# A change to a kernel

A Trainium2 kernel in Tile for eight cores. Each change is traced through the code before it is run; then its result is given, and at the end why.

## The kernel

This version passes the check below.

~~~python
import numpy as np
import ml_dtypes
from concourse import mybir, bass
BF = mybir.dt.bfloat16
F32 = mybir.dt.float32
I32 = mybir.dt.int32
U32 = mybir.dt.uint32
AF = mybir.ActivationFunctionType
ALU = mybir.AluOpType
AX = mybir.AxisListType
EPS = 1e-5
NEG = -1e30
SHIFT = 56.5
SCALE = 1.0 / np.sqrt(8.0)
N_FIRST = 8
def input_shard_spec():
    return {"L0_attn_x": (("core_a", "core_b", "hbm"), None, None)}
def _consts():
    bf = ml_dtypes.bfloat16
    parts = {}
    parts["ident"] = np.eye(128)
    th = 1.0 / 10000.0 ** (np.arange(4) / 4.0)
    fr = np.outer(np.arange(256), th)
    d = np.arange(128) % 8
    parts["cos"] = np.cos(fr)[:, d % 4].T
    parts["sin"] = np.sin(fr)[:, d % 4].T * np.where(d < 4, -1.0, 1.0)[:, None]
    p = np.arange(128)
    parts["headm"] = ((p[:, None] // 8) % 4 == np.arange(4)[None, :]).astype(np.float64)
    q = np.arange(32)[:, None]
    k = np.arange(64)[None, :]
    m = np.where((k > q) & (k <= q + 32), -SHIFT, NEG)
    parts["mask"] = np.tile(m, (4, 1))
    parts["mask0"] = np.tile(np.where(k < 32, NEG, 0.0) + 0.0 * q, (4, 1))
    parts["iota"] = np.tile(np.arange(8)[None, :], (128, 1))
    off = {}
    cols = []
    c = 0
    for n, v in parts.items():
        off[n] = (c, c + v.shape[1])
        c += v.shape[1]
        cols.append(v)
    return np.concatenate(cols, 1).astype(bf), off
def kernel(tc, ins, outs):
    nc = tc.nc
    out = outs[0]
    I = {k.split("_", 1)[1]: v[tuple(slice(None) for _ in v.shape)] for k, v in ins.items()}
    x_d = I["attn_x"].rearrange("b t d -> (b t) d")
    cdata, off = _consts()
    NCOL = cdata.shape[1]
    cst_d = nc.inline_tensor(cdata, name="consts")
    nosync = mybir.DependencyInfo(mybir.DependencyClass.NoSync, mybir.DependencyReason.DATA)
    def after(later, earlier, why):
        tc.add_manual_dep(later.ins, earlier.ins.name, nosync, reason=why)
    with tc.sbuf_pool(name="one", bufs=1) as one, tc.sbuf_pool(name="rot", bufs=3) as rot, \
            tc.psum_pool(name="pp", bufs=7) as pp, tc.psum_pool(name="py", bufs=1) as py, \
            tc.tile_pool(name="dram", bufs=1, space=bass.MemoryType.DRAM) as dram:
        def P(shape, dt=F32, name="p"):
            return pp.tile(shape, dt, name=name, tag="p")
        nc.scalar.preload_act_table_set("natural_log_exp_and_others")
        x = one.tile([128, 4, 128], BF, name="x")
        nc.sync.dma_start(out=x[:].rearrange("p (b t) d -> p b (t d)", b=2), in_=x_d.rearrange("(b p t) d -> p b (t d)", b=2, t=2))
        vA = one.tile([4, 128], BF, name="vA")
        vB = one.tile([7, 128], BF, name="vB")
        gw = one.tile([8, 128], BF, name="gw")
        def row(eng, dst, src):
            eng.dma_start(out=dst, in_=src.unsqueeze(0))
        cst = one.tile([128, NCOL], BF, name="cst")
        nc.sync.dma_start(out=cst[:], in_=cst_d[:, :])
        C = {n: cst[:, a:b] for n, (a, b) in off.items()}
        ident = C["ident"]
        wq = one.tile([128, 128], BF, name="wq")
        wkv = one.tile([128, 2, 32], BF, name="wkv")
        w1T = one.tile([128, 1, 3584], BF, name="w1T")
        w3T = one.tile([128, 1, 3584], BF, name="w3T")
        w2T = one.tile([128, 28, 128], BF, name="w2T")
        w2n = one.tile([128, 3584], BF, name="w2n")
        wo = one.tile([128, 128], BF, name="wo")
        bob = one.tile([128, 128], BF, name="bob")
        bfb = one.tile([128, 128], BF, name="bfb")
        wf1 = one.tile([128, 512], BF, name="wf1")
        wf2 = one.tile([128, 4, 128], BF, name="wf2")
        nc.sync.dma_start(out=wq[:], in_=I["attn_Wq"][:, :])
        nc.gpsimd.dma_start(out=wkv[:, 0], in_=I["attn_Wk"][:, :])
        row(nc.scalar, vA[0:1, :], I["attn_g1"])
        row(nc.scalar, vA[1:2, :], I["attn_b1"])
        row(nc.scalar, vA[2:3, :], I["attn_bq"])
        s_ = I["attn_bk"].rearrange("(o g r d) -> o g r d", o=1, g=4, r=1, d=8).to_broadcast([1, 4, 4, 8])
        nc.gpsimd.dma_start(out=vA[3:4, :].rearrange("o (g r d) -> o g r d", g=4, r=4), in_=s_)
        V = dict(bf1=0, g2=4, b2=5, bv=6)
        nc.gpsimd.dma_start(out=gw[:], in_=I["ffn_gate_w"][:, :])
        nc.sync.dma_start_transpose(out=w1T[:], in_=I["ffn_w1"].rearrange("e f h -> (e f) h"))
        nc.gpsimd.dma_start(out=wkv[:, 1], in_=I["attn_Wv"][:, :])
        nc.gpsimd.dma_start(out=vB[0:4, :], in_=I["attn_bf1"].rearrange("(r c) -> r c", r=4))
        row(nc.gpsimd, vB[4:5, :], I["attn_g2"])
        row(nc.gpsimd, vB[5:6, :], I["attn_b2"])
        nc.gpsimd.dma_start(out=vB[6:7, :].rearrange("o (j d) -> o j d", j=4),
                            in_=I["attn_bv"].rearrange("(o j d) -> o j d", o=1, j=1).to_broadcast([1, 4, 32]))
        nc.sync.dma_start_transpose(out=w3T[:], in_=I["ffn_w3"].rearrange("e f h -> (e f) h"))
        nc.sync.dma_start(out=w2n[:].rearrange("h (e f) -> h e f", e=8), in_=I["ffn_w2"].rearrange("e h f -> h e f"))
        nc.sync.dma_start_transpose(out=w2T[:], in_=w2n[:])
        for j in range(4):
            nc.gpsimd.dma_start(out=wo[32 * j:32 * j + 32, :],
                                in_=I["attn_Wo"].rearrange("(g j d) o -> j g d o", g=4, j=4)[j])
        nc.gpsimd.dma_start(out=bob[:], in_=I["attn_bo"].partition_broadcast(128))
        nc.gpsimd.dma_start(out=bfb[:], in_=I["attn_bf2"].partition_broadcast(128))
        nc.gpsimd.dma_start(out=wf1[:], in_=I["attn_Wf1"][:, :])
        nc.gpsimd.dma_start(out=wf2[:], in_=I["attn_Wf2"].rearrange("(c p) d -> p c d", p=128))
        hT = one.tile([128, 2, 288], BF, name="hT")
        kr = one.tile([128, 2, 288], BF, name="kr")
        vbd = one.tile([128, 32, 2, 9], BF, name="vbd")
        zer = one.tile([128, 128], BF, name="zer")
        onesq = one.tile([128, 128], BF, name="onesq")
        nc.vector.memset(hT[:, :, 0:32], 0.0)
        nc.vector.memset(kr[:, :, 0:32], 0.0)
        nc.vector.memset(vbd[:], 0.0)
        nc.vector.memset(vbd[0:64, :, 0, 8], 1.0)
        nc.vector.memset(vbd[64:128, :, 1, 8], 1.0)
        nc.vector.memset(zer[:], 0.0)
        nc.vector.memset(onesq[:], 1.0)
        def rsqrt(y, v, n, iters):
            t_ = rot.tile([128, n], F32, name="nw%d" % n)
            u_ = rot.tile([128, n], I32, name="nu%d" % n)
            nc.vector.tensor_scalar(out=u_[:], in0=v.bitcast(I32), scalar1=1, scalar2=None, op0=ALU.logical_shift_right)
            nc.vector.tensor_scalar(out=y.bitcast(I32), in0=u_[:], scalar1=-1.0, scalar2=float(0x5F3759DF), op0=ALU.mult, op1=ALU.add)
            for _ in range(iters):
                nc.vector.tensor_tensor(out=t_[:], in0=y, in1=y, op=ALU.mult)
                nc.vector.scalar_tensor_tensor(out=t_[:], in0=t_[:], scalar=-0.5, in1=v, op0=ALU.mult, op1=ALU.mult)
                nc.vector.scalar_tensor_tensor(out=y, in0=t_[:], scalar=1.5, in1=y, op0=ALU.add, op1=ALU.mult)
        st = one.tile([128, 4, 6], F32, name="st")
        mv = one.tile([128, 4, 2], F32, name="mv")
        for t in range(4):
            nc.vector.bn_stats(out=st[:, t], in_=x[:, t])
        for t in range(4):
            nc.vector.bn_aggr(out=mv[:, t], in_=st[:, t])
        mu, var = mv[:, :, 0:1], mv[:, :, 1:2]
        vv = one.tile([128, 8], F32, name="vv")
        rr1 = one.tile([128, 8], F32, name="rr1")
        nc.vector.tensor_scalar(out=vv[:, 0:4], in0=var.squeeze(2), scalar1=EPS, scalar2=None, op0=ALU.add)
        nc.vector.tensor_scalar(out=vv[:, 4:8], in0=var.squeeze(2), scalar1=1.0 + EPS, scalar2=EPS * EPS, op0=ALU.mult, op1=ALU.add)
        lnv = one.tile([128, 8], F32, name="lnv")
        nc.scalar.activation(out=lnv[:], in_=vv[:], func=AF.Ln)
        nc.scalar.activation(out=rr1[:], in_=lnv[:], func=AF.Exp, scale=-0.5)
        r1, r3 = rr1[:, 0:4], rr1[:, 4:8]
        hz = one.tile([128, 4, 128], BF, name="hz")
        for t in range(4):
            nc.vector.tensor_scalar(out=hz[:, t], in0=x[:, t], scalar1=mu[:, t], scalar2=r3[:, t:t + 1],
                                    op0=ALU.subtract, op1=ALU.mult)
        nmr = one.tile([128, 4], F32, name="nmr")
        nc.vector.scalar_tensor_tensor(out=nmr[:], in0=mu.squeeze(2), scalar=-1.0, in1=r1, op0=ALU.mult, op1=ALU.mult)
        def swapped(eng, dst, src, n):
            s = src.rearrange("p (h s d) -> p h s d", h=n, s=2)
            t = dst.rearrange("p (h s d) -> p h s d", h=n, s=2)
            cp = eng.copy if eng is nc.scalar else eng.tensor_copy
            cp(out=t[:, :, 0, :], in_=s[:, :, 1, :])
            cp(out=t[:, :, 1, :], in_=s[:, :, 0, :])
        def transpose4(src, name):
            t_ = P([128, 4, 128], BF, name=name)
            for t in range(4):
                nc.tensor.transpose(t_[:, t], src[:, t], ident)
            return t_
        xp = transpose4(x, "xp")
        xT = one.tile([128, 512], BF, name="xT")
        nc.scalar.copy(out=xT[:], in_=xp[:])
        vAs = one.tile([4, 128], BF, name="vAs")
        swapped(nc.vector, vAs[:], vA[:], 16)
        colp = P([128, 2, 4], BF, name="colp")
        nc.tensor.transpose(colp[:, 0], vA[:], ident[0:4, 0:4])
        nc.tensor.transpose(colp[:, 1], vAs[:], ident[0:4, 0:4])
        cA = one.tile([128, 2, 4], F32, name="cA")
        nc.scalar.copy(out=cA[:], in_=colp[:])
        wkr = one.tile([128, 128], BF, name="wkr")
        nc.scalar.copy(
            out=wkr[:].rearrange("p (g r d) -> p g r d", g=4, r=4),
            in_=wkv[:, 0, :].rearrange("p (g r d) -> p g r d", g=4, r=1).to_broadcast([128, 4, 4, 8]))
        wqs = one.tile([128, 128], BF, name="wqs")
        swapped(nc.vector, wqs[:], wq[:], 16)
        wks = one.tile([128, 128], BF, name="wks")
        swapped(nc.scalar, wks[:], wkr[:], 16)
        headm = one.tile([128, 4], F32, name="headm")
        nc.vector.tensor_copy(out=headm[:], in_=C["headm"])
        hps = []
        for b in range(2):
            hp = P([128, 2, 128], BF, name="hp")
            for t in range(2):
                nc.tensor.transpose(hp[:, t], hz[:, 2 * b + t], ident)
            hps.append(hp)
        hTt = hT[:, :, 32:].rearrange("c b (p t) -> c b t p", t=2)
        nc.vector.tensor_scalar(out=hTt[:, 0], in0=hps[0][:], scalar1=cA[:, 0, 0:1], scalar2=cA[:, 0, 1:2],
                                op0=ALU.mult, op1=ALU.add)
        nc.scalar.activation(out=hTt[:, 1], in_=hps[1][:], func=AF.Identity, scale=cA[:, 0, 0:1], bias=cA[:, 0, 1:2])
        qbd = one.tile([128, 4, 2, 256], BF, name="qbd")
        def project(b):
            qr = rot.tile([128, 256], BF, name="qr")
            for (wa, wb, nm, dst) in ((wkr, wks, 3, kr[:, b, 32:]), (wq, wqs, 2, qr[:])):
                pp_ = P([128, 2, 256], name="pab")
                nc.tensor.matmul(pp_[:, 1], wb[:], hT[:, b, 32:], start=True, stop=True)
                nc.tensor.matmul(pp_[:, 0], wa[:], hT[:, b, 32:], start=True, stop=True)
                ta = rot.tile([128, 256], BF, name="ta")
                tb = rot.tile([128, 256], BF, name="tb")
                tc_ = rot.tile([128, 256], BF, name="tc")
                nc.scalar.activation(out=tb[:], in_=pp_[:, 1], func=AF.Identity, bias=cA[:, 1, nm:nm + 1])
                nc.vector.scalar_tensor_tensor(out=ta[:], in0=pp_[:, 0], scalar=cA[:, 0, nm:nm + 1], in1=C["cos"], op0=ALU.add, op1=ALU.mult)
                nc.vector.tensor_tensor(out=tc_[:], in0=tb[:], in1=C["sin"], op=ALU.mult)
                nc.vector.tensor_tensor(out=dst, in0=ta[:], in1=tc_[:], op=ALU.add)
            for j in range(4):
                if j < 2:
                    nc.vector.tensor_scalar(out=qbd[:, j, b], in0=qr[:], scalar1=headm[:, j:j + 1], scalar2=None, op0=ALU.mult)
                else:
                    nc.scalar.activation(out=qbd[:, j, b], in_=qr[:], func=AF.Copy, scale=headm[:, j:j + 1])
        def values(b):
            vp = P([128, 4, 32], name="vp")
            for a in range(4):
                for half in range(2):
                    i = a + 4 * half
                    nc.tensor.matmul(vp[64 * half:64 * half + 64, a], hT[:, b, 32 * i:32 * i + 64], wkv[:, 1],
                                     start=True, stop=True)
            for half in range(2):
                rws = slice(64 * half, 64 * half + 64)
                nc.scalar.copy(out=vbd[rws, 16 * b:16 * b + 16, half, 0:8],
                               in_=vp[rws].rearrange("p a (g d) -> p (a g) d", g=4))
        last_exp = []
        def scores(b):
            banks = [P([128, 4, 128], name="sps") for _ in range(4)]
            def each(fn):
                for half in range(2):
                    for g in range(4):
                        fn(g, half, slice(32 * g, 32 * g + 32), banks[g][64 * half:64 * half + 64])
            def eye(g):
                return ident[32 * g:32 * g + 32, 32 * g:32 * g + 32].unsqueeze(1)
            each(lambda g, half, rws, o: nc.tensor.matmul(
                o, C["mask"][rws, :], eye(g).to_broadcast([32, 16, 32]), start=True, stop=False))
            for g in range(4):
                nc.tensor.matmul(banks[g][0:64, 0], C["mask0"][32 * g:32 * g + 32, :], eye(g).to_broadcast([32, 4, 32]),
                                 start=False, stop=False)
            for a in range(4):
                each(lambda g, half, rws, o: nc.tensor.matmul(
                    o[:, a], kr[rws, b, 32 * (a + 4 * half):32 * (a + 4 * half) + 64],
                    qbd[rws, :, b, 32 * (a + 4 * half):32 * (a + 4 * half) + 32], start=False, stop=(a == 3)))
            return banks
        def probs(banks):
            pt = []
            for g in range(4):
                p_ = rot.tile([128, 512], BF, name="pt", bufs=8)
                last_exp.append(nc.scalar.activation(out=p_[:], in_=banks[g][:], func=AF.Exp, scale=SCALE))
                pt.append(p_)
            return pt
        rz = one.tile([128, 2, 32], F32, name="rz")
        def attend(b, pt):
            O = P([128, 2, 4, 4, 9], name="O")
            for g in range(4):
                for a in range(4):
                    nc.tensor.matmul(O[:, :, a, g, :], pt[g][:, a * 128:a * 128 + 128], vbd[:, (b * 4 + a) * 4 + g],
                                     start=True, stop=True)
            Of = O[:].rearrange("p h a g e -> p (h a g) e")
            nc.vector.reciprocal(out=rz[:, b], in_=Of[:, :, 8])
            on = rot.tile([128, 32, 8], BF, name="on")
            nc.vector.tensor_tensor(out=on[:], in0=Of[:, :, 0:8], in1=rz[:, b].unsqueeze(2).to_broadcast([128, 32, 8]), op=ALU.mult)
            OTp = P([128, 8, 32], name="OTp")
            onf = on[:].rearrange("p n d -> p (n d)")
            for ha in range(8):
                for j in range(4):
                    nc.tensor.matmul(OTp[32 * j:32 * j + 32, ha], onf[:, 32 * ha:32 * ha + 32], ident[:, 32 * j:32 * j + 32],
                                     start=True, stop=True, tile_position=(0, 32 * j))
            OT = rot.tile([128, 256], BF, name="OT")
            nc.scalar.activation(out=OT[:], in_=OTp[:].rearrange("p n q -> p (n q)"), func=AF.Identity, bias=vcol("bv"))
            return OT
        gwp = P([128, 8], BF, name="gwp")
        nc.tensor.transpose(gwp[:], gw[:], ident[0:8, 0:8])
        gateT = one.tile([128, 8], BF, name="gateT")
        nc.vector.tensor_copy(out=gateT[:], in_=gwp[:])
        sp = P([128, 5, 8], name="sp")
        for t in range(4):
            nc.tensor.matmul(sp[:, t], xT[:, 128 * t:128 * t + 128], gateT[:], start=True, stop=True)
        nc.tensor.matmul(sp[:, 4], onesq[:], gateT[:], start=True, stop=True)
        s = one.tile([128, 4, 8], F32, name="s")
        s0 = one.tile([128, 4, 8], F32, name="s0")
        nc.vector.tensor_tensor(out=s0[:], in0=sp[:, 4:5].to_broadcast([128, 4, 8]), in1=nmr[:].unsqueeze(2).to_broadcast([128, 4, 8]), op=ALU.mult)
        nc.vector.tensor_tensor(out=s[:], in0=sp[:, 0:4], in1=r1.unsqueeze(2).to_broadcast([128, 4, 8]), op=ALU.mult)
        nc.vector.tensor_tensor(out=s[:], in0=s[:], in1=s0[:], op=ALU.add)
        m8 = one.tile([128, 4, 8], F32, name="m8")
        i8 = one.tile([128, 4, 8], U32, name="i8")
        for t in range(4):
            nc.vector.max(out=m8[:, t], in_=s[:, t])
        for t in range(4):
            nc.vector.max_index(out=i8[:, t], in_max=m8[:, t], in_values=s[:, t])
        idf = one.tile([128, 2, 4], F32, name="idf")
        nc.vector.tensor_copy(out=idf[:], in_=i8[:, :, 0:2].rearrange("p t w -> p w t"))
        iota = C["iota"].unsqueeze(1).unsqueeze(1).to_broadcast([128, 2, 4, 8])
        dd = one.tile([128, 2, 4, 8], F32, name="dd")
        ff = one.tile([128, 2, 4, 8], F32, name="ff")
        oh = one.tile([128, 2, 4, 8], F32, name="oh")
        ns = one.tile([128, 4, 8], F32, name="ns")
        tw = m8[:, :, 0:2].rearrange("p t w -> p w t").unsqueeze(3).to_broadcast([128, 2, 4, 8])
        sb = s[:].unsqueeze(1).to_broadcast([128, 2, 4, 8])
        nsb = ns[:].unsqueeze(1).to_broadcast([128, 2, 4, 8])
        nc.vector.tensor_scalar(out=ns[:], in0=s[:], scalar1=-1.0, scalar2=None, op0=ALU.mult)
        nc.vector.tensor_tensor(out=dd[:], in0=sb, in1=tw, op=ALU.subtract)
        nc.vector.tensor_tensor(out=ff[:], in0=nsb, in1=tw, op=ALU.max)
        nc.vector.tensor_tensor(out=oh[:], in0=iota, in1=idf[:].unsqueeze(3).to_broadcast([128, 2, 4, 8]), op=ALU.is_equal)
        ddc = one.tile([128, 2, 4, 8], F32, name="ddc")
        nc.vector.tensor_scalar(out=ddc[:], in0=dd[:], scalar1=0.0, scalar2=None, op0=ALU.min)
        nc.vector.scalar_tensor_tensor(out=ff[:], in0=ff[:], scalar=0.02, in1=dd[:], op0=ALU.mult, op1=ALU.add)
        ee = one.tile([128, 2, 4, 8], F32, name="ee")
        last_exp.append(nc.scalar.activation(out=ee[:], in_=ddc[:], func=AF.Exp))
        nk = one.tile([128, 4, 8], F32, name="nk")
        nc.vector.tensor_scalar(out=nk[:], in0=oh[:, 0], scalar1=-1.0, scalar2=1.0, op0=ALU.mult, op1=ALU.add)
        nc.vector.scalar_tensor_tensor(out=ee[:], in0=ff[:], scalar=0.0, in1=ee[:], op0=ALU.is_ge, op1=ALU.mult)
        nc.vector.tensor_tensor(out=ee[:, 1], in0=ee[:, 1], in1=nk[:], op=ALU.mult)
        sm = one.tile([128, 2, 4], F32, name="sm")
        nc.vector.tensor_reduce(out=sm[:], in_=ee[:], axis=AX.X, op=ALU.add)
        nc.vector.reciprocal(out=sm[:], in_=sm[:])
        nc.vector.tensor_tensor(out=oh[:], in0=oh[:], in1=sm[:].unsqueeze(3).to_broadcast([128, 2, 4, 8]), op=ALU.mult)
        gg = one.tile([128, 32], BF, name="gg")
        nc.vector.tensor_tensor(out=gg[:].rearrange("p (t e) -> p t e", t=4), in0=oh[:, 0], in1=oh[:, 1], op=ALU.add)
        xg = one.tile([128, 8, 512], BF, name="xg")
        def scaled(e):
            gb = P([128, 4, 128], name="gb")
            for t in range(4):
                nc.tensor.matmul(gb[:, t], gg[:, 8 * t + e:8 * t + e + 1].to_broadcast([128, 128]), ident, start=True, stop=True)
            nc.vector.tensor_tensor(out=xg[:, e], in0=gb[:].rearrange("p t n -> p (t n)"), in1=xnT[:], op=ALU.mult)
        project(0)
        banks0 = scores(0)
        values(0)
        pt0 = probs(banks0)
        project(1)
        banks1 = scores(1)
        values(1)
        pt1 = probs(banks1)
        colb = P([128, 7], BF, name="colb")
        nc.tensor.transpose(colb[:], vB[:], ident[0:7, 0:7])
        cB = one.tile([128, 7], F32, name="cB")
        nc.vector.tensor_copy(out=cB[:], in_=colb[:])
        def vcol(n, i=0):
            return cB[:, V[n] + i:V[n] + i + 1]
        xhi = one.tile([128, 4, 128], BF, name="xhi")
        for t in range(4):
            nc.scalar.activation(out=xhi[:, t], in_=x[:, t], func=AF.Identity, scale=r1[:, t:t + 1], bias=nmr[:, t:t + 1])
        xhp = transpose4(xhi, "xhp")
        xnT = one.tile([128, 512], BF, name="xnT")
        nc.scalar.copy(out=xnT[:], in_=xhp[:])
        xn = one.tile([128, 4, 128], F32, name="xn")
        for t in range(4):
            nc.gpsimd.tensor_scalar(out=xn[:, t], in0=x[:, t], scalar1=mu[:, t], scalar2=r1[:, t:t + 1],
                                    op0=ALU.subtract, op1=ALU.mult)
        nc.gpsimd.tensor_tensor(out=xn[:], in0=xn[:], in1=bob[:].unsqueeze(1).to_broadcast([128, 4, 128]), op=ALU.add)
        xb2 = one.tile([128, 4, 128], F32, name="xb2")
        pool_late = nc.gpsimd.tensor_tensor(out=xb2[:], in0=x[:], in1=bfb[:].unsqueeze(1).to_broadcast([128, 4, 128]), op=ALU.add)
        gel = one.tile([128, 4, 2, 256], BF, name="gel")
        res = one.tile([128, 4, 128], F32, name="res")
        gelus = []
        def norm2(b, OT):
            x1 = rot.tile([128, 2, 128], F32, name="x1")
            z2 = rot.tile([128, 2, 128], BF, name="z2")
            st2 = rot.tile([128, 2, 6], F32, name="st2")
            mv2 = rot.tile([128, 2, 2], F32, name="mv2")
            v2 = rot.tile([128, 2], F32, name="v2")
            rr = rot.tile([128, 2], F32, name="rr")
            wps = P([128, 2, 128], name="wps")
            OTt = OT[:].rearrange("c (p t) -> c t p", t=2)
            for t in range(2):
                nc.tensor.matmul(wps[:, t], OTt[:, t], wo[:], start=True, stop=True)
            nc.vector.tensor_tensor(out=x1[:], in0=wps[:], in1=xn[:, 2 * b:2 * b + 2], op=ALU.add)
            for t in range(2):
                nc.vector.bn_stats(out=st2[:, t], in_=x1[:, t])
            for t in range(2):
                nc.vector.bn_aggr(out=mv2[:, t], in_=st2[:, t])
            nc.vector.tensor_scalar(out=v2[:], in0=mv2[:, :, 1], scalar1=EPS, scalar2=None, op0=ALU.add)
            rsqrt(rr[:], v2[:], 2, 2)
            for t in range(2):
                nc.vector.tensor_scalar(out=z2[:, t], in0=x1[:, t], scalar1=mv2[:, t, 0:1], scalar2=rr[:, t:t + 1],
                                        op0=ALU.subtract, op1=ALU.mult)
            nc.gpsimd.tensor_tensor(out=res[:, 2 * b:2 * b + 2], in0=x1[:], in1=xb2[:, 2 * b:2 * b + 2], op=ALU.add)
            return z2
        def norm2_t(z2):
            z2p = P([128, 2, 128], BF, name="z2p")
            for t in range(2):
                nc.tensor.transpose(z2p[:, t], z2[:, t], ident)
            h2T = rot.tile([128, 256], BF, name="h2T")
            nc.vector.tensor_scalar(out=h2T[:], in0=z2p[:].rearrange("p t n -> p (t n)"), scalar1=vcol("g2"), scalar2=vcol("b2"),
                                    op0=ALU.mult, op1=ALU.add)
            return h2T
        def ffn1(b, h2T):
            for cc in range(2):
                fp = P([128, 2, 256], name="fp")
                for k in range(2):
                    c = cc * 2 + k
                    nc.tensor.matmul(fp[:, k], wf1[:, c * 128:c * 128 + 128], h2T[:], start=True, stop=True)
                    gelus.append(nc.scalar.activation(out=gel[:, c, b], in_=fp[:, k], func=AF.Gelu, bias=vcol("bf1", c)))
        y = py.tile([128, 4, 128], F32, name="y", tag="y")
        nc.tensor.matmul(y[:], zer[:], xnT[:], start=True, stop=False)
        def ffn2(b):
            for t in range(2):
                for c in range(4):
                    nc.tensor.matmul(y[:, 2 * b + t], gel[:, c, b, t * 128:t * 128 + 128], wf2[:, c], start=False, stop=False)
        silus = []
        its = []
        def expert_in(c):
            h1 = P([128, 512], name="h1")
            h3 = P([128, 512], name="h3")
            nc.tensor.matmul(h1[:], w1T[:, 0, c * 128:c * 128 + 128], xnT[:], start=True, stop=True)
            e0, e1 = (c * 128) // 448, (c * 128 + 127) // 448
            if e0 == e1:
                nc.tensor.matmul(h3[:], w3T[:, 0, c * 128:c * 128 + 128], xg[:, e0], start=True, stop=True)
            else:
                nc.tensor.matmul(h3[0:64], w3T[:, 0, c * 128:c * 128 + 64], xg[:, e0], start=True, stop=True)
                nc.tensor.matmul(h3[64:128], w3T[:, 0, c * 128 + 64:c * 128 + 128], xg[:, e1], start=True, stop=True)
            sl = rot.tile([128, 512], BF, name="sl", bufs=4)
            silus.append(nc.scalar.activation(out=sl[:], in_=h1[:], func=AF.Silu))
            it = rot.tile([128, 512], BF, name="it", bufs=12)
            nc.vector.tensor_tensor(out=it[:], in0=h3[:], in1=sl[:], op=ALU.mult)
            its.append(it)
        def expert_out(c):
            for t in range(4):
                nc.tensor.matmul(y[:, t], its[c][:, t * 128:t * 128 + 128], w2T[:, c], start=False, stop=(c == 27 and t == 3))
        z20 = norm2(0, attend(0, pt0))
        scaled(0)
        scaled(1)
        expert_in(0)
        z21 = norm2(1, attend(1, pt1))
        for c in range(1, 4):
            expert_in(c)
        scaled(2)
        h2T0 = norm2_t(z20)
        for c in range(4, 6):
            expert_in(c)
        h2T1 = norm2_t(z21)
        for c in range(6, N_FIRST):
            expert_in(c)
        ffn1(0, h2T0)
        ffn1(1, h2T1)
        for c in range(N_FIRST):
            expert_out(c)
        scaled(3)
        for c in range(N_FIRST, N_FIRST + 2):
            expert_in(c)
        ffn2(0)
        ffn2(1)
        nxt = 4
        for c in range(N_FIRST + 2, 28):
            if nxt < 8 and (c + 3) * 128 + 127 >= nxt * 448:
                scaled(nxt)
                nxt += 1
            expert_in(c)
            expert_out(c - 2)
        expert_out(26)
        expert_out(27)
        for i, si in enumerate(silus):
            for e_ in last_exp:
                after(si, e_, "act table order")
            if i >= N_FIRST:
                for g_ in gelus:
                    after(si, g_, "act table order")
        for g_ in gelus:
            after(g_, silus[N_FIRST - 1], "act table order")
        mine = one.tile([128, 4, 128], BF, name="mine")
        nc.vector.tensor_tensor(out=mine[:], in0=y[:], in1=res[:], op=ALU.add)
        every = one.tile([128, 8, 2, 256], BF, name="every")
        with tc.collective(replica_groups=[list(range(8))], shared_outs=[every[:]], sems=1) as cc:
            for sg in cc.barrier_signals:
                tc.add_manual_dep(sg, pool_late.ins.name, nosync, reason="pool order")
            (recv,) = cc.sems
            cc.remote_dma_broadcast_einops(every[:].rearrange("p r b n -> p r (b n)"), mine[:].rearrange("p t d -> p (t d)"),
                                           remote_sem=recv, repeat="R p f -> S p R f")
            cc.wait_inc(recv, 16, acquire=[every[:]])
        o_d = out.rearrange("s (p t) d -> p s (t d)", t=2)
        ev = every[:].rearrange("p r b n -> p (r b) n")
        nc.sync.dma_start(out=o_d[:, 0:8], in_=ev[:, 0:8])
        nc.scalar.dma_start(out=o_d[:, 8:16], in_=ev[:, 8:16])
~~~

## The check

Each version is built for the chip and then run in the instruction-level simulator with its race detector on. The run must end, and the outputs must be finite and agree with the reference within bounds. A version can fail by a data race, a semaphore race, a deadlock, NaN or inf, wrong values, a read of memory that it has not written, or a refusal by the build. The simulator fills memory that was never written with NaN and refuses most reads of bytes that still belong to an earlier tile. Tile gives a tile its slot at its first write; tiles of one tag take their slots in the order in which the code first writes them, while other ready work may be reordered; a deadlock over slots is found when the kernel is built.

## Change 1, to the kernel above

~~~diff
--- before.py
+++ after.py
@@ -1,6 +1,8 @@
 import numpy as np
 import ml_dtypes
 from concourse import mybir, bass
+from concourse.libnrt import TRN2_NUM_CORES_PER_NODE, PhysicalAddress, physical_to_logical_core_id
+from concourse.kernels.custom_comms.operand import get_peer_info
 BF = mybir.dt.bfloat16
 F32 = mybir.dt.float32
 I32 = mybir.dt.int32
@@ -13,6 +15,7 @@
 SHIFT = 56.5
 SCALE = 1.0 / np.sqrt(8.0)
 N_FIRST = 8
+N_SPLIT = 20
 def input_shard_spec():
     return {"L0_attn_x": (("core_a", "core_b", "hbm"), None, None)}
 def _consts():
@@ -84,27 +87,27 @@
         row(nc.scalar, vA[0:1, :], I["attn_g1"])
         row(nc.scalar, vA[1:2, :], I["attn_b1"])
         row(nc.scalar, vA[2:3, :], I["attn_bq"])
+        nc.gpsimd.dma_start(out=gw[:], in_=I["ffn_gate_w"][:, :])
         s_ = I["attn_bk"].rearrange("(o g r d) -> o g r d", o=1, g=4, r=1, d=8).to_broadcast([1, 4, 4, 8])
         nc.gpsimd.dma_start(out=vA[3:4, :].rearrange("o (g r d) -> o g r d", g=4, r=4), in_=s_)
         V = dict(bf1=0, g2=4, b2=5, bv=6)
-        nc.gpsimd.dma_start(out=gw[:], in_=I["ffn_gate_w"][:, :])
-        nc.sync.dma_start_transpose(out=w1T[:], in_=I["ffn_w1"].rearrange("e f h -> (e f) h"))
         nc.gpsimd.dma_start(out=wkv[:, 1], in_=I["attn_Wv"][:, :])
         nc.gpsimd.dma_start(out=vB[0:4, :], in_=I["attn_bf1"].rearrange("(r c) -> r c", r=4))
         row(nc.gpsimd, vB[4:5, :], I["attn_g2"])
         row(nc.gpsimd, vB[5:6, :], I["attn_b2"])
         nc.gpsimd.dma_start(out=vB[6:7, :].rearrange("o (j d) -> o j d", j=4),
                             in_=I["attn_bv"].rearrange("(o j d) -> o j d", o=1, j=1).to_broadcast([1, 4, 32]))
+        nc.sync.dma_start_transpose(out=w1T[:], in_=I["ffn_w1"].rearrange("e f h -> (e f) h"))
+        for j in range(4):
+            nc.sync.dma_start(out=wo[32 * j:32 * j + 32, :],
+                              in_=I["attn_Wo"].rearrange("(g j d) o -> j g d o", g=4, j=4)[j])
+        nc.sync.dma_start(out=bob[:], in_=I["attn_bo"].partition_broadcast(128))
+        nc.sync.dma_start(out=bfb[:], in_=I["attn_bf2"].partition_broadcast(128))
         nc.sync.dma_start_transpose(out=w3T[:], in_=I["ffn_w3"].rearrange("e f h -> (e f) h"))
         nc.sync.dma_start(out=w2n[:].rearrange("h (e f) -> h e f", e=8), in_=I["ffn_w2"].rearrange("e h f -> h e f"))
+        nc.sync.dma_start(out=wf1[:], in_=I["attn_Wf1"][:, :])
+        nc.sync.dma_start(out=wf2[:], in_=I["attn_Wf2"].rearrange("(c p) d -> p c d", p=128))
         nc.sync.dma_start_transpose(out=w2T[:], in_=w2n[:])
-        for j in range(4):
-            nc.gpsimd.dma_start(out=wo[32 * j:32 * j + 32, :],
-                                in_=I["attn_Wo"].rearrange("(g j d) o -> j g d o", g=4, j=4)[j])
-        nc.gpsimd.dma_start(out=bob[:], in_=I["attn_bo"].partition_broadcast(128))
-        nc.gpsimd.dma_start(out=bfb[:], in_=I["attn_bf2"].partition_broadcast(128))
-        nc.gpsimd.dma_start(out=wf1[:], in_=I["attn_Wf1"][:, :])
-        nc.gpsimd.dma_start(out=wf2[:], in_=I["attn_Wf2"].rearrange("(c p) d -> p c d", p=128))
         hT = one.tile([128, 2, 288], BF, name="hT")
         kr = one.tile([128, 2, 288], BF, name="kr")
         vbd = one.tile([128, 32, 2, 9], BF, name="vbd")
@@ -203,7 +206,7 @@
                 nc.vector.tensor_tensor(out=tc_[:], in0=tb[:], in1=C["sin"], op=ALU.mult)
                 nc.vector.tensor_tensor(out=dst, in0=ta[:], in1=tc_[:], op=ALU.add)
             for j in range(4):
-                if j < 2:
+                if j < 2 or b == 1:
                     nc.vector.tensor_scalar(out=qbd[:, j, b], in0=qr[:], scalar1=headm[:, j:j + 1], scalar2=None, op0=ALU.mult)
                 else:
                     nc.scalar.activation(out=qbd[:, j, b], in_=qr[:], func=AF.Copy, scale=headm[:, j:j + 1])
@@ -318,26 +321,26 @@
             for t in range(4):
                 nc.tensor.matmul(gb[:, t], gg[:, 8 * t + e:8 * t + e + 1].to_broadcast([128, 128]), ident, start=True, stop=True)
             nc.vector.tensor_tensor(out=xg[:, e], in0=gb[:].rearrange("p t n -> p (t n)"), in1=xnT[:], op=ALU.mult)
+        xhi = one.tile([128, 4, 128], BF, name="xhi")
+        for t in range(4):
+            nc.scalar.activation(out=xhi[:, t], in_=x[:, t], func=AF.Identity, scale=r1[:, t:t + 1], bias=nmr[:, t:t + 1])
+        xhp = transpose4(xhi, "xhp")
+        xnT = one.tile([128, 512], BF, name="xnT")
+        nc.scalar.copy(out=xnT[:], in_=xhp[:])
         project(0)
         banks0 = scores(0)
         values(0)
         pt0 = probs(banks0)
-        project(1)
-        banks1 = scores(1)
-        values(1)
-        pt1 = probs(banks1)
         colb = P([128, 7], BF, name="colb")
         nc.tensor.transpose(colb[:], vB[:], ident[0:7, 0:7])
         cB = one.tile([128, 7], F32, name="cB")
         nc.vector.tensor_copy(out=cB[:], in_=colb[:])
         def vcol(n, i=0):
             return cB[:, V[n] + i:V[n] + i + 1]
-        xhi = one.tile([128, 4, 128], BF, name="xhi")
-        for t in range(4):
-            nc.scalar.activation(out=xhi[:, t], in_=x[:, t], func=AF.Identity, scale=r1[:, t:t + 1], bias=nmr[:, t:t + 1])
-        xhp = transpose4(xhi, "xhp")
-        xnT = one.tile([128, 512], BF, name="xnT")
-        nc.scalar.copy(out=xnT[:], in_=xhp[:])
+        project(1)
+        banks1 = scores(1)
+        values(1)
+        pt1 = probs(banks1)
         xn = one.tile([128, 4, 128], F32, name="xn")
         for t in range(4):
             nc.gpsimd.tensor_scalar(out=xn[:, t], in0=x[:, t], scalar1=mu[:, t], scalar2=r1[:, t:t + 1],
@@ -393,31 +396,46 @@
                 for c in range(4):
                     nc.tensor.matmul(y[:, 2 * b + t], gel[:, c, b, t * 128:t * 128 + 128], wf2[:, c], start=False, stop=False)
         silus = []
-        its = []
-        def expert_in(c):
+        its = {}
+        def hidden3(dst, c, tok):
+            e0, e1 = (c * 128) // 448, (c * 128 + 127) // 448
+            if e0 == e1:
+                nc.tensor.matmul(dst, w3T[:, 0, c * 128:c * 128 + 128], xg[:, e0, tok], start=True, stop=True)
+            else:
+                nc.tensor.matmul(dst[0:64], w3T[:, 0, c * 128:c * 128 + 64], xg[:, e0, tok], start=True, stop=True)
+                nc.tensor.matmul(dst[64:128], w3T[:, 0, c * 128 + 64:c * 128 + 128], xg[:, e1, tok], start=True, stop=True)
+        def expert_in(c, b=None):
             h1 = P([128, 512], name="h1")
             h3 = P([128, 512], name="h3")
-            nc.tensor.matmul(h1[:], w1T[:, 0, c * 128:c * 128 + 128], xnT[:], start=True, stop=True)
-            e0, e1 = (c * 128) // 448, (c * 128 + 127) // 448
-            if e0 == e1:
-                nc.tensor.matmul(h3[:], w3T[:, 0, c * 128:c * 128 + 128], xg[:, e0], start=True, stop=True)
+            if b is None:
+                nc.tensor.matmul(h1[:], w1T[:, 0, c * 128:c * 128 + 128], xnT[:], start=True, stop=True)
+                hidden3(h3[:], c, slice(0, 512))
             else:
-                nc.tensor.matmul(h3[0:64], w3T[:, 0, c * 128:c * 128 + 64], xg[:, e0], start=True, stop=True)
-                nc.tensor.matmul(h3[64:128], w3T[:, 0, c * 128 + 64:c * 128 + 128], xg[:, e1], start=True, stop=True)
+                tok = slice(256 * b, 256 * b + 256)
+                for k in range(2):
+                    nc.tensor.matmul(h1[:, 256 * k:256 * k + 256], w1T[:, 0, (c + k) * 128:(c + k) * 128 + 128], xnT[:, tok],
+                                     start=True, stop=True)
+                for k in range(2):
+                    hidden3(h3[:, 256 * k:256 * k + 256], c + k, tok)
             sl = rot.tile([128, 512], BF, name="sl", bufs=4)
             silus.append(nc.scalar.activation(out=sl[:], in_=h1[:], func=AF.Silu))
             it = rot.tile([128, 512], BF, name="it", bufs=12)
             nc.vector.tensor_tensor(out=it[:], in0=h3[:], in1=sl[:], op=ALU.mult)
-            its.append(it)
-        def expert_out(c):
-            for t in range(4):
-                nc.tensor.matmul(y[:, t], its[c][:, t * 128:t * 128 + 128], w2T[:, c], start=False, stop=(c == 27 and t == 3))
+            its[(c, b)] = it
+        def expert_out(c, b=None):
+            if b is None:
+                for t in range(4):
+                    nc.tensor.matmul(y[:, t], its[(c, b)][:, t * 128:t * 128 + 128], w2T[:, c], start=False, stop=False)
+            else:
+                for k in range(2):
+                    for t in range(2):
+                        nc.tensor.matmul(y[:, 2 * b + t], its[(c, b)][:, k * 256 + t * 128:k * 256 + t * 128 + 128], w2T[:, c + k],
+                                         start=False, stop=(b == 1 and c + k == 27 and t == 1))
         z20 = norm2(0, attend(0, pt0))
+        z21 = norm2(1, attend(1, pt1))
         scaled(0)
         scaled(1)
-        expert_in(0)
-        z21 = norm2(1, attend(1, pt1))
-        for c in range(1, 4):
+        for c in range(0, 4):
             expert_in(c)
         scaled(2)
         h2T0 = norm2_t(z20)
@@ -430,20 +448,22 @@
         ffn1(1, h2T1)
         for c in range(N_FIRST):
             expert_out(c)
-        scaled(3)
-        for c in range(N_FIRST, N_FIRST + 2):
-            expert_in(c)
+        for e in range(3, 8):
+            scaled(e)
         ffn2(0)
         ffn2(1)
-        nxt = 4
-        for c in range(N_FIRST + 2, 28):
-            if nxt < 8 and (c + 3) * 128 + 127 >= nxt * 448:
-                scaled(nxt)
-                nxt += 1
-            expert_in(c)
-            expert_out(c - 2)
-        expert_out(26)
-        expert_out(27)
+        lag = []
+        todo = [(c, None) for c in range(N_FIRST, N_SPLIT)] + [(c, b) for b in range(2) for c in range(N_SPLIT, 28, 2)]
+        mine = one.tile([128, 4, 128], BF, name="mine")
+        for cb in todo:
+            expert_in(*cb)
+            lag.append(cb)
+            if len(lag) > 2:
+                expert_out(*lag.pop(0))
+        for cb in lag:
+            expert_out(*cb)
+        for b in range(2):
+            nc.vector.tensor_tensor(out=mine[:, 2 * b:2 * b + 2], in0=y[:, 2 * b:2 * b + 2], in1=res[:, 2 * b:2 * b + 2], op=ALU.add)
         for i, si in enumerate(silus):
             for e_ in last_exp:
                 after(si, e_, "act table order")
@@ -452,17 +472,27 @@
                     after(si, g_, "act table order")
         for g_ in gelus:
             after(g_, silus[N_FIRST - 1], "act table order")
-        mine = one.tile([128, 4, 128], BF, name="mine")
-        nc.vector.tensor_tensor(out=mine[:], in0=y[:], in1=res[:], op=ALU.add)
-        every = one.tile([128, 8, 2, 256], BF, name="every")
-        with tc.collective(replica_groups=[list(range(8))], shared_outs=[every[:]], sems=1) as cc:
+        every = one.tile([128, 2, 8, 256], BF, name="every")
+        o_d = out.rearrange("(r b) (p t) d -> b p r (t d)", b=2, t=2)
+        phys = {}
+        for node in range(4):
+            for k in range(TRN2_NUM_CORES_PER_NODE):
+                phys[(node, physical_to_logical_core_id(k, node))] = k
+        with tc.collective(replica_groups=[list(range(8))], shared_outs=[every[:]], sems=2) as cc:
             for sg in cc.barrier_signals:
                 tc.add_manual_dep(sg, pool_late.ins.name, nosync, reason="pool order")
-            (recv,) = cc.sems
-            cc.remote_dma_broadcast_einops(every[:].rearrange("p r b n -> p r (b n)"), mine[:].rearrange("p t d -> p (t d)"),
-                                           remote_sem=recv, repeat="R p f -> S p R f")
-            cc.wait_inc(recv, 16, acquire=[every[:]])
-        o_d = out.rearrange("s (p t) d -> p s (t d)", t=2)
-        ev = every[:].rearrange("p r b n -> p (r b) n")
-        nc.sync.dma_start(out=o_d[:, 0:8], in_=ev[:, 0:8])
-        nc.scalar.dma_start(out=o_d[:, 8:16], in_=ev[:, 8:16])
+            for b in range(2):
+                for arm in tc.SwitchCoreId([mybir.EngineType.Pool], n=256):
+                    rank = arm.logical % 8
+                    node = arm.node_id_4
+                    def peer(r):
+                        return PhysicalAddress.from_phys(phys[(node, arm.logical - rank + r)], node_id=node)
+                    to = get_peer_info(arm.pa, peer(0))
+                    cc.remote_dma(every[:, b, rank], mine[:, 2 * b:2 * b + 2].rearrange("p t d -> p (t d)"), remote_sem=cc.sems[b],
+                                  pid=to.peer_pid, routing_id=to.peer_routing_id, dma_engine_mask=to.peer_dma_mask)
+                    if rank == 0:
+                        n = sum(bin(get_peer_info(peer(r), arm.pa).peer_dma_mask).count("1") for r in range(8))
+                        cc.wait_inc(cc.sems[b], n, acquire=[every[:, b]])
+        for b in range(2):
+            eng = nc.sync if b == 0 else nc.scalar
+            eng.dma_start(out=o_d[b], in_=every[:, b])
~~~

### Trace

1. Hunks in order.
 - Two imports and `N_SPLIT = 20` are added.
 - The `gw` load moves up on gpsimd. The loads of `wo`, `bob`, `bfb`, `wf1`, `wf2` move from gpsimd to sync, between the transposes.
 - In `project`, batch 1 scales all four `qbd` heads on vector.
 - `xhi`/`xhp`/`xnT` move ahead of `project(0)`. `colb`/`cB`/`vcol` move ahead of `project(1)`.
 - `its` becomes a dict; `hidden3` and the half-batch forms of `expert_in` and `expert_out` are added.
 - `attend(1)` moves ahead of `scaled(0)`; `scaled(3..7)` are issued together; a `todo` list with a lag replaces the old loop.
 - `mine` is written in two halves.
 - `every` becomes `[128, 2, 8, 256]`. The broadcast becomes per-core `remote_dma` calls under `SwitchCoreId`, with two semaphores; the output stores are split by `b`.

2. Moved loads. Does sync accept them? The Trainium skill's DMA page ties casts and accumulates to the gpsimd queue. `wo`, `bob`, `bfb`, `wf1`, `wf2` are BF tiles, so a float32 source would be a cast. The printed lines load `x`, `wq` and `w2n`, also BF, on sync, and `dma_start_transpose` needs 2-byte sources. The dtypes of the attention weights not loaded that way are not printed; `attn_Wq`, `attn_g1` and `attn_bq` come in on HWDGE queues uncast, so bf16 is the consistent reading. `wo[32*j:32*j+32]` takes 4·8 rows of 128, which is 32 rows. All transposes stay on sync, hence one transposing stream. `w2T` reads `w2n` and Tile orders that pair.

3. Names and first reads. `scaled` reads `xnT`, now written before `project(0)`, from `r1`, `nmr` and `x`, all earlier. `attend` uses `vcol("bv")`, and `cB` is written before the first `attend`. `headm` is F32 `[128,4]` and serves vector for j = 2, 3, as it already did for j = 0, 1. Every `qbd[:, j, 1]` is still written before `scores(1)`.

4. PSUM slots: seven of tag `p`, one for `y`. `xhp` is freed by the `xnT` copy. `project(0)` takes two `pab` tiles in turn, `scores(0)` four banks, `values(0)` one `vp`; the exps free the banks. `colb` is freed by `cB`, whose inputs are the `vB` loads and `ident`. `project(1)` and `scores(1)` then repeat the pattern, with no producer waiting on a later tile. `attend(1)` needs `pt1`, four of the eight `pt` slots, and `O`, `OTp`, `wps` in turn; none of them waits for a Silu.

5. Do the table-order edges close a loop with slots? Silus 0–7 follow all exps, which sit earlier. Gelus follow `silus[7]`. The two `ffn1` calls make four `fp` tiles, first written after `h1`/`h3` of chunk 7; silu 7 needs only its `h1`, so the gelus run and release them. `scaled(3..7)` take five `gb` tiles, each freed by vector. Silu 8 follows the gelus, and its `h1` is written after the `gb` tiles. No cycle.

6. `it` slots, twelve. Chunks 0–7 hold eight until `expert_out(0..7)`. In the `todo` loop the first two trips only append. On the third, c = 10, `lag` holds 8, 9, 10 and chunk 8 is popped. At most three live. On the last trip, (26, 1), (22, 1) is popped; (24, 1) and (26, 1) drain afterwards. `sl` has four slots, each read by one product.

7. Half-batch arithmetic. `todo` has 12 full chunks, then c = 20, 22, 24, 26 for b = 0 and again for b = 1. For (24, 1): `tok` is 256..511; k = 0 writes `h1[:, 0:256]`, k = 1 `h1[:, 256:512]`. `hidden3` for c = 24 has 3072//448 = 6 and 3199//448 = 7, so it splits at row 64: 3136 = 7·448 exactly. Chunk 25 gives 7 and 7. The second `start=True` in a bank clears bits but not data, as the PSUM page says, and nothing accumulates there afterwards. `expert_out` reads `k*256 + t*128` against `w2T[:, c + k]` into `y[:, 2*b + t]`. Each of 28 chunks reaches each of four token tiles once.

8. `y` is one bank. Does `mine` for b = 0 read it while the PE still writes b = 1? Both `mine` adds are traced after the last `expert_out`, and Tile serializes any two engines on one bank within a tensor, so both follow the last matmul. No `start=True` touches `y` after the `zer` matmul. The single `stop` falls at (26, 1), k = 1, t = 1, the last matmul.

9. Space: `every` stays 8 KiB per partition, `mine` 1 KiB; the tags keep their sizes.

10. The collective. Every arm computes `peer(0)`, so all eight ranks send their `mine` half to rank 0 of the group, at `every[:, b, rank]`, raising `cc.sems[b]`. Rank 0 alone executes `cc.wait_inc(cc.sems[b], n, ...)`, with n summing the mask bits of the eight senders toward it. Each b has its own semaphore, so increments of b = 1 cannot meet the wait of b = 0. Rank 0 sends its own b = 0 part before waiting, and no other rank has a `cc.wait_inc` in its arm, so no ring of waits forms over `cc.sems`.

11. What do ranks 1–7 store? Their `every` receives nothing, yet `eng.dma_start(out=o_d[b], in_=every[:, b])` runs on each core: NaN-filled bytes go into their own `out`. Whether the check reads the outputs of ranks 1–7, or faults on a plain DMA of such bytes, is not shown. `input_shard_spec` names only the input. If only rank 0's copy is the result, those bytes are never looked at.

12. Rank 0's output. `o_d` is `(r b) (p t) d -> b p r (t d)`, so `o_d[b]` is `[p, 8, 256]`, equal in shape to `every[:, b]`; sequence r·2 + b matches the former s order. The stores follow the acquire of `every[:, b]`.

13. The arm's `phys` lookups and the peer masks rest on library lines not printed. The old wait of 16 for eight senders implies two increments per sender.

14. Weighing. The compute reordering holds: no slot cycle, no lost chunk, no bank conflict. The riskiest access is the output store of `every` on ranks 1–7, which no printed line closes; it would surface as unwritten data or NaN if those cores are examined. On rank 0, `cc.wait_inc(cc.sems[b], n, acquire=[every[:, b]])` closes it. The gather is complete and consistent for a result taken from rank 0, so a pass is forecast by a small margin.

Verdict before the run: it passes the check (chance of passing: 57 in 100).

### Result

The version read memory that it had not written, or went out of bounds.

~~~text
concourse.bass_interp.WorkerFailure: Worker process crashed during simulation: 4 (exit code 1)
Worker 4 raised RuntimeError: Attempt to read data for sbuf tensor every_1105 (id: 167) accessed memory that's uninitialized
~~~

## Trying a fix

Step 11 found it. Worker 4 is a core on which `every` (the message's `every_1105`) is never filled: each arm sends only to `peer(0)`, yet every core runs the stores. Filling `every` on all eight keeps each core's `out` complete, unlike guarding the stores.

~~~diff
--- before.py
+++ after.py
@@ -475,23 +475,11 @@
         every = one.tile([128, 2, 8, 256], BF, name="every")
         o_d = out.rearrange("(r b) (p t) d -> b p r (t d)", b=2, t=2)
-        phys = {}
-        for node in range(4):
-            for k in range(TRN2_NUM_CORES_PER_NODE):
-                phys[(node, physical_to_logical_core_id(k, node))] = k
         with tc.collective(replica_groups=[list(range(8))], shared_outs=[every[:]], sems=2) as cc:
             for sg in cc.barrier_signals:
                 tc.add_manual_dep(sg, pool_late.ins.name, nosync, reason="pool order")
             for b in range(2):
-                for arm in tc.SwitchCoreId([mybir.EngineType.Pool], n=256):
-                    rank = arm.logical % 8
-                    node = arm.node_id_4
-                    def peer(r):
-                        return PhysicalAddress.from_phys(phys[(node, arm.logical - rank + r)], node_id=node)
-                    to = get_peer_info(arm.pa, peer(0))
-                    cc.remote_dma(every[:, b, rank], mine[:, 2 * b:2 * b + 2].rearrange("p t d -> p (t d)"), remote_sem=cc.sems[b],
-                                  pid=to.peer_pid, routing_id=to.peer_routing_id, dma_engine_mask=to.peer_dma_mask)
-                    if rank == 0:
-                        n = sum(bin(get_peer_info(peer(r), arm.pa).peer_dma_mask).count("1") for r in range(8))
-                        cc.wait_inc(cc.sems[b], n, acquire=[every[:, b]])
+                cc.remote_dma_broadcast_einops(every[:, b], mine[:, 2 * b:2 * b + 2].rearrange("p t d -> p (t d)"),
+                                               remote_sem=cc.sems[b], repeat="R p f -> S p R f")
+                cc.wait_inc(cc.sems[b], 16, acquire=[every[:, b]])
         for b in range(2):
             eng = nc.sync if b == 0 else nc.scalar
~~~

Each half now goes from all eight cores to all eight, filling `every[:, b]`, `[128, 8, 256]`, on each. Eight senders add 2 apiece, so each of the two semaphores gains 16, and each store waits for its own half. SBUF sizes stay. The new risks are a broadcast into a slice of the shared tensor, two broadcasts in one collective, and a fault in the reordered compute that the crash hid. Chance of passing: 85 in 100.

The patched version passed the check.

The pass confirms that filling `every` on all eight cores closes the read, and that two broadcasts with a wait of 16 each run clean; it was not run on a chip. The patch cures the fault. It gives up the change's gather to rank 0, but keeps the two halves and the reordered compute. Another place to mend, storing on rank 0 alone, was not tried.

## Why change 1 failed

The deciding rule is the check's own: a `dma_start` that reads an SBUF tile never written fails, on whichever core it happens. Before the change, the broadcast's `repeat="R p f -> S p R f"` filled `every` on every core, ahead of stores that all cores share.

On a chip SBUF holds some bytes, so ranks 1 to 7 would store stale data and rank 0's gather would be untouched. Not run.

The trace in hindsight. Step 11 found the fault. It then let the matter go: whether the check "faults on a plain DMA of such bytes, is not shown". It was shown. The check's own text lists "a read of memory that it has not written" as a failure, and a DMA's source is a read. Whose output is compared is another matter. So the step's last line, that if only rank 0's copy is the result "those bytes are never looked at", is false: the store itself reads them, and the simulator refuses that read before any NaN reaches `out`. Step 14 repeats the slip by making the fault depend on cores being "examined" and by forecasting a pass for a result taken from rank 0.

Step 10 says "Rank 0 alone executes" the wait. By default `cc.wait_inc` executes nothing: it declares a count that later accesses of the `acquire=` buffer wait for. Its claim that no ring of waits forms survives. Rank 0 does not stop for the count in its arm either; its later store of `every[:, b]` is what waits. The other ranks' arms announce no count, and the join after the arms only pads them up to rank 0's total, so nothing that their stores wait for brings data. The patched version announces 16 for each half on every core, and there data does come with the count.

Steps 4 to 8 hold on a recount, and the patched version passes with the compute they trace left as it was.

To carry over. When an all-to-all broadcast becomes a gather to one rank, check on every other rank who writes the receive buffer before any code common to all cores reads it, whether or not those ranks' outputs are compared.
